# A change to a kernel

A Trainium2 kernel in raw Bass. Each change is traced through the code before it is run; then its result is given, and at the end why.

## The inputs

From the reference program:

~~~python
kernel_name = 'mk_metaformer_d2_conv_nhwc768_r4_6e9143'
~~~

The reference program's inputs, by name, type and shape:

~~~text
x: float32 [8, 16, 16, 192]
L0_conv_w_qkv: float32 [576, 192]
L0_conv_b_qkv: float32 [576]
L0_conv_w_proj: float32 [192, 192]
L0_conv_b_proj: float32 [192]
L0_ffn_Wg: float32 [32, 192]
L0_ffn_e_bias: float32 [32]
L0_ffn_W_gate_up: float32 [32, 192, 928]
L0_ffn_W_down: float32 [32, 464, 192]
L0_ffn_Wsg: float32 [192, 928]
L0_ffn_Wsu: float32 [192, 928]
L0_ffn_Wsd: float32 [928, 192]
L1_conv_Wq: float32 [192, 192]
L1_conv_bq: float32 [192]
L1_conv_Wk: float32 [192, 192]
L1_conv_bk: float32 [192]
L1_conv_Wv: float32 [192, 192]
L1_conv_bv: float32 [192]
L1_conv_Wo: float32 [192, 192]
L1_conv_bo: float32 [192]
L1_ffn_norm1_w: float32 [192]
L1_ffn_w_qkv: float32 [192, 288]
L1_ffn_w_out: float32 [192, 192]
L1_ffn_norm2_w: float32 [192]
L1_ffn_w_router: float32 [192, 16]
L1_ffn_w_gate_up: float32 [16, 192, 768]
L1_ffn_w_down: float32 [16, 384, 192]
~~~

## The kernel

This version passes the check below. Parts that the changes do not touch are left out, as marked.

~~~python
from contextlib import ExitStack
import numpy as np
import concourse.bass as bass
from concourse import mybir
P = 128
B, IMG, C = 8, 16, 192
NT = B * IMG * IMG // P
TOK = NT * P
NH, HD = 12, 16
WIN = 7
KC, KP = 2, C // 2
E0, I0, IS0, TOP0, CAP = 32, 464, 928, 6, 48
# ... lines 13 to 16 left out
SC = IS0 // DP0
E1, FF, NKV = 16, 384, 3
REP = NH // NKV
# ... lines 20 to 25 stand in the diff
DOWN_ROWS = ((0, 112), (112, DP0))
F32 = mybir.dt.float32
BF16 = mybir.dt.bfloat16
I32 = mybir.dt.int32
# ... lines 30 to 32 left out
AX = mybir.AxisListType.X
CF = {}
CB = {}
def _lay(table, items):
    at = 0
    for name, n in items:
        table[name] = (at, n)
# ... lines 40 to 46 stand in the diff
    f = np.zeros((P, NCF), np.float32)
    b = np.zeros((P, NCB), np.float32)
    p = np.arange(P)
    def put(arr, table, name, val):
        at, n = table[name]
        arr[:, at:at + n] = np.asarray(val, np.float32).reshape(P, n) if np.ndim(val) > 1 else val
    put(f, CF, "ident", np.eye(P))
    put(f, CF, "iota_slot", np.arange(CAP))
    put(f, CF, "iota_tok", np.arange(P))
    s = np.arange(2)[None, :, None] * P + p[:, None, None]
    inv = (1.0 / np.float32(10000.0) ** (np.arange(0, HD, 2, dtype=np.float32) / HD)).astype(np.float32)
    ang = (s.astype(np.float32) * inv[None, None, :]).astype(np.float32)
    put(f, CF, "cos", np.concatenate([np.cos(ang), np.cos(ang)], 2).reshape(P, -1))
    put(f, CF, "sin", np.concatenate([np.sin(ang), np.sin(ang)], 2).reshape(P, -1))
    put(f, CF, "tiles", np.arange(16) * P)
    put(f, CF, "sorted", np.arange(NSORT))
# ... lines 63 to 68 stand in the diff
    start = np.clip(np.arange(IMG) - WIN // 2, 0, IMG - WIN)
    m = np.zeros((P, 2, 2, KW0))
    for t, k0 in ((0, 0), (1, 2 * P - KW0)):
        q, k = t * P + p, k0 + np.arange(KW0)
# ... lines 73 to 75 left out
        m[:, t] = np.where(seen, 0.0, NEG)[:, None, :]
    put(b, CB, "mask_n", m.reshape(P, -1))
    w = np.where(p[:, None] // IMG == p[None] // IMG, 0.0, NEG)
    put(b, CB, "mask_w", np.tile(w, (1, 4)))
    c0 = np.where(p[:, None] >= p[None], 0.0, NEG)
    put(b, CB, "mask_c0", np.tile(c0, (1, 4)))
    k2 = np.arange(2 * P)
    put(b, CB, "mask_c1", np.tile(np.where(P + p[:, None] >= k2[None], 0.0, NEG), (1, 2)))
    put(b, CB, "tokinfo", np.stack([np.zeros(P), p, np.ones(P), np.ones(P), p, np.ones(P)], 1))
# ... lines 85 to 105 left out
def build(nc, d, out):
    ctx = ExitStack()
    with ctx:
        def sb(name, shape, dt=F32):
            return ctx.enter_context(nc.sbuf_tensor(name, shape, dt))
# ... lines 111 to 114 left out
        def cst(name):
            at, n = CF[name]
            return cf[:, at:at + n]
        def cstb(name, off=0, n=None):
            at, m = CB[name]
# ... lines 120 to 126 stand in the diff
        wqkv = sb("wqkv", [KP, KC, 3 * C])
        wproj = sb("wproj", [KP, KC, C])
        brow = sb("brow", [P, 4 * C])
# ... lines 130 to 134 left out
        wr1 = sb("wr1", [KP, KC, E1])
# ... lines 136 to 139 left out
        R = sb("R", [P, E1 * (GU1 + DN1)])
        gu1_all = R[0:KP, 0:E1 * GU1].rearrange("p (e k f) -> p e k f", e=E1, k=KC)
        dn1_all = R[:, E1 * GU1:E1 * (GU1 + DN1)].rearrange("p (e c f) -> p e c f", e=E1, c=DC1)
        low, high = [0], [E1 * (GU1 + DN1)]
        def carve(words, at_end):
# ... lines 145 to 151 left out
            return R[:, start:start + words]
# ... lines 153 to 160 left out
        slot_rows = R[:, rows_at:rows_at + NPAIR * ROW].rearrange("p (j c) -> p j c", j=NPAIR)
        pair_w = R[:, rows_at + C:rows_at + C + NPAIR * (ROW + 2)].rearrange("p (j c) -> p j c", j=NPAIR)[:, :, 0:2]
# ... lines 163 to 170 left out
        row0 = carve(2 * (C + E0), True).rearrange("p (t c) -> p t c", t=2)
# ... lines 172 to 197 left out
        ids_i = sb("ids_i", [P, NPAIR], I32)
        ids_rel = sb("ids_rel", [P, NPAIR])
        scratch = sb("scratch", [P, 16])
        h_words = sb("h_words", [P, 2 * I0])
        h_sb = h_words[:, :].rearrange("p (r f) -> p r f", r=2)
        tmp = h_words[:, 0:2 * C].rearrange("p (t c) -> p t c", t=2)
        u_sb = h_words[:, 2 * C:4 * C].rearrange("p (t c) -> p t c", t=2)
# ... lines 205 to 212 stand in the diff
        xsT = sb("xsT", [KP, 2, KC, P])
        wslot = sb("wslot", [P, NPAIR, 2])
        wsl = sb("wsl", [P, NPAIR])
        y_f = sb("y_f", [P, 2, C])
        counts = sb("counts", [P, 6, E1])
        cmp = sb("cmp", [P, E1, 16])
        cmp2 = sb("cmp2", [P, NSORT, E1])
        slot_g = sb("slot_g", [P, NT, E1])
        slots = sb("slots", [P, 2, NT])
# ... lines 222 to 227 stand in the diff
        GATE = [T0, T1, O0, O1, S0, S1]
# ... lines 229 to 236 stand in the diff
            if name not in S:
                S[name] = sem(name)
            return S[name]
# ... lines 240 to 254 left out
        for n in ("cf_loaded", "cb_loaded", "x0_loaded", "x_loaded", "wqkv_loaded", "wa_loaded", "wc_loaded",
                  "wf_loaded", "ffn1_loaded", "row_stored", "set",
                  "a_var", "a_rstd", "a_xn", "a_tn", "a_xT", "a_xTc", "a_logits", "a_expl", "a_mask", "a_pos",
                  "a_onehot", "a_ids", "a_gu", "a_silu", "a_h", "a_shared", "a_row", "a_link", "a_pool", "a_done",
                  "b_idf", "b_x", "b_rows_first", "b_rows_rest", "b_weights", "b_link", "b_done",
# ... lines 260 to 270 stand in the diff
            psem(n)
        block = ctx.enter_context(nc.Block())
        def settle():
            nc.vector.memset(scratch[:, 0:1], 0.0)
# ... lines 275 to 306 left out
        def split_qk(a, i, link):
# ... lines 308 to 314 left out
            def first():
# ... lines 316 to 326 left out
            def places_k():
                nc.vector.tensor_copy(part(1, 3, 2, 2), part(1, 0).to_broadcast([P, nk, 2, HD]))
                nc.vector.tensor_copy(part(1, 2, 2, 5), part(1, 1).to_broadcast([P, nk, 2, HD]))
                nc.vector.tensor_copy(one(1, 6), one(1, 4)).then_inc(psem("parts"), 1)
            return [first,
# ... lines 332 to 418 left out
        def attention_dve(dve, a, i, link, between={}):
# ... lines 420 to 435 left out
            for u in range(a.n + 4):
                if u < a.n:
# ... lines 438 to 440 left out
                    nc.vector.tensor_reduce(neg_max[:, u % 4, 0:g],
                                            SCORE[u % 4][:, 0:g * kw].rearrange("p (g k) -> p g k", g=g),
                                            AX, ALU.max, negate=True).then_inc(psem("max"), 1)
# ... lines 444 to 450 left out
        def attention_act(act, a, i, before={}):
# ... lines 452 to 478 left out
        def qk_copies_act(act, a, i):
            def step(n, h0, heads, bank):
                await_(act, a, "qkT", i, n + 1)
                nc.scalar.activation(qkT[:, h0:h0 + heads, :].rearrange("p h t -> p (h t)"),
                                     bank[:, :].bitcast(BF16)[:, 0:heads * 256], ACT.Copy,
                                     scale=float(HD) ** -0.5).then_inc(psem("qkTa"), 1)
# ... lines 485 to 491 left out
        def transpose_pair(pe, src):
            for t in range(2):
                for k in range(KC):
                    ins = nc.tensor.transpose(M0[0:KP, k * 256 + t * P:k * 256 + (t + 1) * P],
                                              src[:, t, 0:C].rearrange("p (f k) -> p k f", k=KC)[:, k, :], ident)
# ... lines 497 to 517 left out
        def conv_qkv_dve(dve, a, brow, i):
            for t, bank in qk_banks(a):
                await_(dve, a, "qkv", i, t + 1)
                nc.vector.tensor_tensor(qk.rearrange("p (s t h) e -> p s t (h e)", s=2, t=2)[:, :, t, :],
                                        bank[:, 0:2 * C].rearrange("p (s n) -> p s n", s=2),
                                        brow[:, 0:2 * C].rearrange("p (s n) -> p s n", s=2), ALU.add)\
# ... lines 524 to 528 left out
            for n, vt, src in parts:
                ins = nc.vector.tensor_tensor(v_sb[0:n, vt, :, 0:HD], src.rearrange("p (h e) -> p h e", e=HD),
                                              brow[0:n, 2 * C:3 * C].rearrange("p (h e) -> p h e", e=HD), ALU.add)
            ins.then_inc(psem("v"), 1)
        def turns(eng, n, body, first=0):
            with eng.Fori(first, n - 1) as i:
                body(i, True)
            body(n - 1, False)
        def tile_x(i, t):
            return x_all[:, bass.ds(2 * i + t, 1), :].rearrange("p a c -> p (a c)")
        def image_x(i):
            return x_all[:, bass.ds(2 * i, 2), :]
        def two(psum_cols):
            return psum_cols.rearrange("p (t c) -> p t c", t=2)
        def add_bias(link, i):
            link(nc.vector.tensor_tensor(image_x(i), image_x(i),
                                         brow[:, 3 * C:4 * C].unsqueeze(1).to_broadcast([P, 2, C]), ALU.add))
        def ln_stats(link, i, ready):
            settle()
            for t in range(2):
                (link if t else link.inc)(nc.vector.bn_stats(stats[:, t, :], tile_x(i, t)))
            settle()
# ... lines 551 to 553 left out
        def ln_apply(dst, i):
            for t in range(2):
                ins = nc.vector.tensor_scalar(dst[:, t, 0:C], tile_x(i, t), mean_var[:, t, 0:1], rstd[:, t:t + 1],
                                              ALU.subtract, ALU.mult)
# ... lines 558 to 560 left out
        dn1_d = d["L1_ffn_w_down"].rearrange("e (p c) f -> p e (c f)", c=DC1)
        gu0_d = d["L0_ffn_W_gate_up"].rearrange("(j r h) (p k) f -> r j p h (k f)", r=2, h=2, k=KC)
        dn0_d = d["L0_ffn_W_down"].rearrange("(j r h) (p c) f -> r j p h (c f)", r=2, h=2, c=DC0)
# ... lines 564 to 571 stand in the diff
        def _(sp):
            x_d = d["x"].rearrange("(n p) c -> p n c", p=P)
            sp.dma_start(x_all[:, 0:2, :], x_d[:, 0:2, :]).then_inc(s("x0_loaded"), 16)
            sp.dma_start(cf[:, :], d["cf"]).then_inc(s("cf_loaded"), 16)
            sp.dma_start(wqkv[:, :, :], chunked(d["L0_conv_w_qkv"])).then_inc(s("wqkv_loaded"), 16)
            sp.dma_start(brow[:, :], d["brow0"]).then_inc(s("wqkv_loaded"), 16)
            sp.dma_start(y0_words[:, 0:NCB], d["cb"]).then_inc(s("cb_loaded"), 16)
            sp.dma_start(x_all[:, 2:NT, :], x_d[:, 2:NT, :]).then_inc(s("x_loaded"), 16)
            for dst, src in ((wproj, chunked(d["L0_conv_w_proj"])),
                             (wg0, chunked(d["L0_ffn_Wg"])), (ebias, d["ebias"]),
                             (wsg, chunked(d["L0_ffn_Wsg"])), (wsu, chunked(d["L0_ffn_Wsu"]))):
                sp.dma_start(dst[:, :] if len(dst.shape) == 2 else dst[:, :, :], src).then_inc(s("wa_loaded"), 16)
            for p0, p1 in DOWN_ROWS:
                sp.dma_start(wsd[p0:p1, :, :], d["L0_ffn_Wsd"].rearrange("(c p) n -> p c n", p=DP0)[p0:p1, :, :])\
                    .then_inc(s("wa_loaded"), 16)
            def load_pair(jj, r):
                sp.dma_start(ring_gu[r].rearrange("p h k f -> p h (k f)"), gu0_d[r][jj]).then_inc(s(f"ring_gu{r}"), 16)
                for p0, p1 in DOWN_ROWS:
                    sp.dma_start(ring_dn[r].rearrange("p h c f -> p h (c f)")[p0:p1, :, :], dn0_d[r][jj][p0:p1, :, :])\
                        .then_inc(s(f"ring_dn{r}"), 16)
            for r in range(2):
                load_pair(0, r)
            for dst, src in ((wqkvf, chunked(d["L1_ffn_w_qkv"])), (wof, chunked(d["L1_ffn_w_out"])),
# ... lines 595 to 603 stand in the diff
                    .then_inc(s("row_stored"), 16)
            sp.wait_ge(s("a_done"), B + 1)
            for dst, src in ((wqkv, chunked(d["L1_conv_w"])), (wproj, chunked(d["L1_conv_Wo"])), (brow, d["brow1"])):
                sp.dma_start(dst[:, :] if len(dst.shape) == 2 else dst[:, :, :], src).then_inc(s("wc_loaded"), 16)
            with sp.Fori(1, NPAIR // 2) as jj:
                for r in range(2):
                    sp.wait_ge(s(f"b_gu{r}"), 2 * jj)
                    sp.dma_start(ring_gu[r].rearrange("p h k f -> p h (k f)"),
                                 gu0_d[r][bass.ds(jj, 1)].rearrange("a p h w -> (a p) h w"))\
                        .then_inc(s(f"ring_gu{r}"), 16)
                sp.wait_ge(s("b_y"), jj)
                for r in range(2):
                    for p0, p1 in DOWN_ROWS:
                        sp.dma_start(ring_dn[r].rearrange("p h c f -> p h (c f)")[p0:p1, :, :],
                                     dn0_d[r][bass.ds(jj, 1), p0:p1, :, :].rearrange("a p h w -> (a p) h w"))\
                            .then_inc(s(f"ring_dn{r}"), 16)
            sp.wait_ge(s("b_y"), NPAIR // 2)
            sp.dma_start(gu1_flat[:, 0:EARLY, :], gu1_d[:, 0:EARLY, :]).then_inc(s("ffn1_loaded"), 16)
            sp.wait_ge(s("c_done"), B)
# ... lines 623 to 632 stand in the diff
                sp.dma_start(o[:, n, :], x_all[:, n, :]).then_inc(s("stored"), 16)
            sp.wait_ge(s("stored"), 16 * NT)
        @block.gpsimd
        def _(pool):
            def root(link, src, eps):
                link(nc.gpsimd.tensor_tensor(rstd[:, :], src, cst("neg")[:, eps:eps + 2], ALU.add))
                return nc.gpsimd.tensor_tensor(rstd[:, :], rstd[:, :], cst("neg")[:, 0:2], ALU.pow)
# ... lines 640 to 653 left out
            turns(pool, B, a_body)
            pool.wait_ge(s("b_idf"), 1)
            pool.wait_ge(s("row_stored"), 16 * B + 16)
            for j in range(NPAIR):
                pool.indirect_dma_start(out=slot_rows[:, j, :], out_offset=None, in_=rows0[:, :],
                                        in_offset=bass.IndirectOffsetOnAxis(ids_i[:, j:j + 1], 0))\
                    .then_inc(s("b_rows_first" if j < 2 else "b_rows_rest"), 16)
            def b_x(jj):
                nc.gpsimd.tensor_copy(xs[:, :, :], slot_rows[:, bass.ds(2 * jj, 2), 0:C]).then_inc(s("b_x"), 1)
# ... lines 663 to 670 left out
            def c_onehot(link, i):
                for t in range(2):
                    nc.gpsimd.tensor_tensor(scratch[:, 9:10], cst("back"), cst("back"), ALU.add)
                    for j in range(NPAIR):
                        ins = nc.gpsimd.tensor_scalar(comb_s[:, t, j, :], cst("iota_tok"), ids_rel[:, j:j + 1], None,
# ... lines 676 to 678 left out
                    link(nc.gpsimd.tensor_tensor(ids_rel[:, :], ids_rel[:, :], cst("back").to_broadcast([P, NPAIR]),
                                                 ALU.add))
# ... lines 681 to 686 left out
            def c_body(i, more):
# ... lines 688 to 691 left out
                if more:
                    pool.wait_ge(s("c_comb"), 2 * i + 4)
                    c_root(link, "c_var", 2 * i + 3, mv, EPS6)
# ... lines 695 to 726 stand in the diff
                act.wait_ge(s("a_xT"), k)
                copy_pair(xnT).then_inc(s("a_xTc"), 1)
            a_head(0, 1)
# ... lines 730 to 745 left out
            turns(act, B, a_body)
# ... lines 747 to 751 left out
            nc.scalar.activation(xs[:, :, :], slot_rows[:, 0:2, 0:C], ACT.Copy).then_inc(s("b_x"), 1)
# ... lines 753 to 761 left out
            turns(act, NPAIR // 2, b_body)
# ... lines 763 to 768 left out
            def c_body(i, more):
                def squares(n):
                    act.wait_ge(s("c_u"), 2 * i + n + 1)
                    for t in range(2):
                        ins = nc.scalar.activation(tmp[:, t, :], u_sb[:, t, :], ACT.Square, scale=float(C) ** -0.5,
# ... lines 774 to 780 left out
                def router():
                    act.wait_ge(s("c_negmax"), i + 1)
                    for t in range(2):
                        ins = nc.scalar.activation(expl[:, t, 0:E1], M1[:, t * E1:(t + 1) * E1], ACT.Exp,
# ... lines 785 to 795 left out
            turns(act, B, c_body)
            def f_rows(n):
                act.wait_ge(s("f_xT"), n + 2)
# ... lines 799 to 801 left out
            def f_body(n, more):
                for r in range(2):
                    act.wait_ge(s(f"f_gu{r}"), 2 * n + 1)
                    nc.scalar.activation(h_sb[:, r, 0:FF], (S0, O0)[r][:, 0:FF], ACT.Silu)\
                        .then_inc(s(f"f_silu{r}"), 1)
                act.wait_ge(s("f_hT0"), n + 1)
                nc.scalar.activation(hTs[:, 0, 0:FF], PT[0][:, 0:FF], ACT.Copy).then_inc(s("f_hTc0"), 1)
                if more:
                    f_rows(n + 1)
            turns(act, NSORT // 2, f_body)
        @block.vector
        def _(dve):
            nc.vector.memset(v_sb[:, :, :, :], 1.0)
            nc.vector.memset(v_causal[:, :, :, :], 1.0)
            nc.vector.memset(choice[:, :, :, :], BIG)
            nc.vector.memset(before0[:, :], 0.0)
# ... lines 818 to 824 stand in the diff
                return (lambda: ln_stats(link, i, s("a_var")),
                        lambda: (dve.wait_ge(s("a_rstd"), k), ln_apply(xn, i).then_inc(s("a_xn"), 1)))
            link = Links(dve, s("a_link"), 0, A_FIRST)
            dve.wait_ge(s("cf_loaded"), 16)
            dve.wait_ge(s("x0_loaded"), 16)
            run(a_norm(link, 0, 1))
# ... lines 831 to 837 stand in the diff
            link.end()
            dve.wait_ge(s("set"), 1)
            nc.vector.memset(onehot[0][:, :, :], 0.0)
# ... lines 841 to 844 left out
            def a_tail(link, i):
                dve.wait_ge(s("a_shared"), i + 1)
                link(nc.vector.tensor_tensor(image_x(i), image_x(i), two(M0[:, 0:2 * C]), ALU.add))
                dve.wait_ge(s("a_ids"), i + 1)
                link(nc.vector.tensor_tensor(ids_acc[:, :, :], ids_acc[:, :, :],
                                             M1[:, 64:64 + 3 * NPAIR].rearrange("p (j n) -> p j n", n=3), ALU.add))
                link(nc.vector.tensor_scalar(tokinfo[:, :, 0], tokinfo[:, :, 0], 2.0, None, ALU.add))
                nc.vector.memset(scratch[:, 15:16], 0.0).then_inc(s("a_done"), 1)
            def a_body(i, more, first=False):
                link = Links(dve, s("a_link"), i, LINKS["A"])
                link.base = link.base + (A_FIRST if first else A_FIRST - A_TAIL)
                between = {} if first else {1: lambda: a_tail(link, i - 1)}
# ... lines 857 to 861 left out
                link(nc.vector.tensor_tensor(image_x(i), image_x(i), two(M1[:, 0:2 * C]), ALU.add))
# ... lines 863 to 865 left out
                ln_apply(row0, i).then_inc(s("a_tn"), 1)
# ... lines 867 to 870 left out
                link(nc.vector.tensor_scalar(sig[:, :, :], expl[:, :, :], 1.0, None, ALU.add))
                link(nc.vector.reciprocal(sig[:, :, :], sig[:, :, :]))
                link(nc.vector.tensor_tensor(choice[:, :, 0, 0:E0], sig[:, :, :],
                                             ebias[:, :].unsqueeze(1).to_broadcast([P, 2, E0]), ALU.add))
                n = E0 + 8 - TOP0
                settle()
                for t in range(2):
                    (link if t else link.inc)(nc.vector.max(top8[:, t, 0, :], choice[:, t, 0, 0:n]))
                settle()
# ... lines 880 to 884 left out
                link(nc.vector.tensor_tensor(expl[:, :, :], sig[:, :, :], mask[:, :, :], ALU.mult))
                link(nc.vector.tensor_reduce(wsum[:, :, 0], expl[:, :, :], AX, ALU.add))
                link(nc.vector.tensor_scalar(wsum[:, :, 0], wsum[:, :, 0], 1e-20, None, ALU.add))
                link(nc.vector.reciprocal(wsum[:, :, 1], wsum[:, :, 0]))
                for t in range(2):
                    ins = nc.vector.tensor_scalar(row0[:, t, C:C + E0], expl[:, t, :], wsum[:, t, 1:2], 2.5,
                                                  ALU.mult, ALU.mult)
                ins.then_inc(s("a_row"), 1)
                for c in range(SC):
                    dve.wait_ge(s("a_silu"), SC * i + c + 1)
                    nc.vector.tensor_tensor(hT[:, c, :], gate_act(c), GATE[c % 6][0:DP0, 256:512], ALU.mult)\
# ... lines 896 to 898 left out
                link(nc.vector.tensor_scalar(sig[:, :, :], mask[:, :, :], -4096.0, 4096.0, ALU.mult, ALU.add))
                dve.wait_ge(s("a_pos"), i + 1)
                link(nc.vector.tensor_tensor(pos[:, :, :], two(M1[:, 0:2 * E0]), sig[:, :, :], ALU.add))
                for t in range(2):
                    ins = nc.vector.tensor_tensor(onehot[t][:, :, 0:CAP],
                                                  cst("iota_slot").unsqueeze(1).to_broadcast([P, E0, CAP]),
                                                  pos[:, t, :].unsqueeze(2).to_broadcast([P, E0, CAP]), ALU.is_equal)
                ins.then_inc(s("a_onehot"), 1)
                for t in range(2):
                    link(nc.vector.tensor_tensor(before0[:, :], before0[:, :], mask_b[:, t, :], ALU.add))
                if not more:
                    a_tail(link, i)
                elif not first:
# ... lines 912 to 927 left out
            def b_body(jj, more):
# ... lines 929 to 941 left out
                nc.vector.memset(scratch[:, 14:15], 0.0).then_inc(s("b_yc"), 1)
# ... lines 943 to 973 left out
            def c_body(i, more):
# ... lines 975 to 981 left out
                nc.vector.memset(scratch[:, 13:14], 0.0).then_inc(s("c_u"), 1)
# ... lines 983 to 991 left out
                for t, bank in ((0, S0), (1, S1)):
# ... lines 993 to 995 left out
                    for wait, dst, tab in ((link.inc, rope_c, "cos"), (link, rope_s, "sin")):
                        wait(nc.vector.tensor_tensor(dst, raw, cst(tab)[:, t * HD:(t + 1) * HD].unsqueeze(1)
                                                     .to_broadcast([P, 15, HD]), ALU.mult))
                    h = HD // 2
                    for r0, h0, n in ((q0, 0, NH), (k0, NH, nk)):
# ... lines 1001 to 1003 left out
                        (link if h0 else link.inc)(nc.vector.tensor_tensor(qk[:, r0:r0 + n, h:HD], sn[:, :, 0:h],
                                                                           c[:, :, h:HD], ALU.add))
# ... lines 1006 to 1019 left out
                link(nc.vector.tensor_tensor(u_sb[:, :, :], u_sb[:, :, :], two(M1[:, 0:2 * C]), ALU.add))
                nc.vector.memset(scratch[:, 13:14], 0.0).then_inc(s("c_u"), 1)
                link(nc.vector.tensor_tensor(image_x(i), image_x(i), two(M1[:, 0:2 * C]), ALU.add))
# ... lines 1023 to 1025 left out
                dve.wait_ge(s("c_m"), i + 1)
                rms(1, row0, 4 * i + (5 if more else 4)).then_inc(s("c_mr"), 1)
                if more:
                    run(copies[1:])
                def highest_logit():
                    dve.wait_ge(s("c_logits"), i + 1)
                    nc.vector.tensor_reduce(wsum[:, :, 0], two(M1[:, 0:2 * E1]), AX, ALU.max, negate=True)\
                        .then_inc(s("c_negmax"), 1)
                q0 = E0 - E1
                def probabilities():
                    dve.wait_ge(s("c_expl"), i + 1)
                    link(nc.vector.reciprocal(wsum[:, :, 1], wsum[:, :, 1]))
                    for t in range(2):
                        (link if t else link.inc)(nc.vector.tensor_scalar(choice[:, t, 0, q0:E0], expl[:, t, 0:E1],
                                                                          wsum[:, t, 1:2], None, ALU.mult))
                def highest():
                    settle()
# ... lines 1043 to 1046 left out
                def strike():
                    settle()
# ... lines 1049 to 1053 left out
                def masks():
                    for k in range(2):
                        (link if k else link.inc)(nc.vector.tensor_scalar(
                            mask12_all[:, bass.ds(2 * i, 2), k, :], left[:, :, k, q0:E0], NEG / 2, None, ALU.is_le))
                def earlier():
                    for t in range(2):
                        link(nc.vector.tensor_tensor(before_all[:, bass.ds(2 * i + t + 1, 1), :],
                                                     before_all[:, bass.ds(2 * i + t, 1), :],
                                                     mask12_all[:, bass.ds(2 * i + t, 1), 0, :], ALU.add))
                def weights():
                    link(nc.vector.tensor_tensor(wsum[:, :, 0], top8[:, :, 0, 7], top8[:, :, 1, 7], ALU.add))
                    link(nc.vector.reciprocal(wsum[:, :, 1], wsum[:, :, 0]))
                    for k in range(2):
                        ins = nc.vector.tensor_tensor(w12_all[:, bass.ds(2 * i, 2), k], top8[:, :, 1 - k, 7],
                                                      wsum[:, :, 1], ALU.mult)
# ... lines 1069 to 1076 left out
            turns(dve, B, c_body)
            done = [0]
            def elink(ins):
# ... lines 1080 to 1085 stand in the diff
                                          cst("tiles").unsqueeze(1).to_broadcast([P, E1, 16]), ALU.is_gt))
            elink(nc.vector.tensor_reduce(counts[:, 1, :], cmp[:, :, :], AX, ALU.add))
            elink(nc.vector.tensor_copy(counts[:, 2, :], counts[:, 1, :]))
            cur, step = 2, 1
            while step < E1:
                nxt = 5 - cur
                elink(nc.vector.tensor_copy(counts[:, nxt, 0:step], counts[:, cur, 0:step]))
                elink(nc.vector.tensor_tensor(counts[:, nxt, step:E1], counts[:, cur, step:E1],
                                              counts[:, cur, 0:E1 - step], ALU.add))
                cur, step = nxt, 2 * step
            elink(nc.vector.tensor_tensor(counts[:, 4, :], counts[:, cur, :], counts[:, 1, :], ALU.subtract))
            elink(nc.vector.tensor_scalar(counts[:, 5, :], counts[:, 4, :], float(P), None, ALU.mult))
            elink(nc.vector.tensor_tensor(slot_g[:, :, :], T0[:, 0:NT * E1].rearrange("p (n e) -> p n e", e=E1),
                                          counts[:, 5, :].unsqueeze(1).to_broadcast([P, NT, E1]), ALU.add))
            elink(nc.vector.tensor_tensor(cmp[:, :, :], slot_g[:, :, :], mask12_all[:, :, 1, :], ALU.mult))
            elink(nc.vector.tensor_reduce(slots[:, 0, :], cmp[:, :, :], AX, ALU.add))
            elink(nc.vector.tensor_tensor(cmp[:, :, :], slot_g[:, :, :], mask12_all[:, :, 0, :], ALU.mult))
# ... lines 1103 to 1115 stand in the diff
                    nc.vector.tensor_tensor(h_sb[:, r, 0:FF], h_sb[:, r, 0:FF], (S1, O1)[r][:, 0:FF], ALU.mult)\
# ... lines 1117 to 1136 stand in the diff
            pe.wait_ge(s("wqkv_loaded"), 32)
            def a_head(i):
# ... lines 1139 to 1143 left out
            pe.wait_ge(s("set"), 1)
# ... lines 1145 to 1148 left out
            def a_body(i, more):
# ... lines 1150 to 1152 left out
                transpose_pair(pe, row0).then_inc(s("a_tT"), 1)
# ... lines 1154 to 1159 left out
                for c in range(SC):
# ... lines 1161 to 1166 left out
                    for half, w in ((0, wsg), (1, wsu)):
                        for k in range(KC):
                            ins = nc.tensor.matmul(GATE[c % 6][0:DP0, half * 256:(half + 1) * 256],
# ... lines 1170 to 1203 left out
            turns(pe, B, a_body)
            pe.wait_ge(s("a_done"), B + 1)
            def b_rows(jj):
                pe.wait_ge(s("b_x"), jj + 1)
                for r in range(2):
                    for k in range(KC):
                        ins = nc.tensor.transpose(M0[0:KP, r * 256 + k * P:r * 256 + (k + 1) * P],
                                                  xs[:, r, :].rearrange("p (f k) -> p k f", k=KC)[:, k, :], ident)
# ... lines 1212 to 1248 left out
            turns(pe, NPAIR // 2, b_body)
# ... lines 1250 to 1271 left out
            def c_body(i, more):
# ... lines 1273 to 1294 left out
                transpose_pair(pe, row0).then_inc(s("c_xT"), 1)
                def logits():
                    pe.wait_ge(s("c_xTc"), 3 * i + (4 if more else 3))
                    for t in range(2):
                        for k in range(KC):
                            ins = nc.tensor.matmul(M1[:, t * E1:(t + 1) * E1], xnT[:, k, t * P:(t + 1) * P],
# ... lines 1301 to 1307 left out
            turns(pe, B, c_body)
            pe.wait_ge(s("c_done"), B)
            tri, ones = cstb("tri"), cstb("ones")
            for n in range(NT):
                nc.tensor.matmul(T0[:, n * E1:(n + 1) * E1], tri, mask12_all[:, n, 0, :], start=True, stop=False)
                nc.tensor.matmul(T0[:, n * E1:(n + 1) * E1], ones, before_all[:, n, :], start=False, stop=True)
            nc.tensor.matmul(T1[:, 0:E1], ones, before_all[:, NT, :], start=True, stop=True).then_inc(s("e_pos"), 1)
            pe.wait_ge(s("e_tiles"), 1)
            pe.wait_ge(s("ffn1_loaded"), 16 * 3)
            def f_rows(n):
                for r in range(2):
# ... lines 1319 to 1325 stand in the diff
                        for r in range(2)]
            def f_gate_up(n, expert):
                pe.wait_ge(s("f_xTc"), n + 1)
                for r in range(2):
                    for part, bank in enumerate(((S0, S1), (O0, O1))[r]):
                        for k in range(KC):
                            ins = nc.tensor.matmul(bank[:, 0:FF], xsT[:, r, k, :],
                                                   gu1_all[:, bass.ds(expert[r], 1), k, part * FF:(part + 1) * FF]
                                                   .rearrange("p a f -> p (a f)"),
                                                   start=(k == 0), stop=(k == KC - 1))
                        ins.then_inc(s(f"f_gu{r}"), 1)
            f_rows(0)
            f_gate_up(0, experts(0))
            def f_body(n, more):
                expert = experts(n)
                if more:
                    following = experts(n + 1)
                for r in range(2):
                    pe.wait_ge(s(f"f_h{r}"), n + 1)
                    for c in range(DC1):
                        ins = nc.tensor.transpose(PT[r][:, c * P:(c + 1) * P],
                                                  h_sb[:, r, 0:FF].rearrange("p (f c) -> p c f", c=DC1)[:, c, :], ident)
                    ins.then_inc(s(f"f_hT{r}"), 1)
                    if r == 0 and more:
                        f_rows(n + 1)
                pe.wait_ge(s("f_yc"), n + 1)
                for r in range(2):
                    pe.wait_ge(s(f"f_hTc{r}"), n + 1)
                    for c in range(DC1):
                        ins = nc.tensor.matmul(M1[:, r * C:(r + 1) * C], hTs[:, r, c * P:(c + 1) * P],
                                               dn1_all[:, bass.ds(expert[r], 1), c, :].rearrange("p a f -> p (a f)"),
                                               start=(c == 0), stop=(c == DC1 - 1))
                ins.then_inc(s("f_y"), 1)
                if more:
                    f_gate_up(n + 1, following)
            turns(pe, NSORT // 2, f_body)
SHAPES = {"x": (TOK, C), "cf": (P, NCF), "cb": (P, NCB), "L0_conv_w_qkv": (C, 3 * C), "L0_conv_w_proj": (C, C),
# ... lines 1363 to 1365 left out
          "L1_ffn_w_out": (C, C), "norm_w": (P, 2 * C), "L1_ffn_w_router": (C, E1),
          "L1_ffn_w_gate_up": (E1, C, 2 * FF), "L1_ffn_w_down": (E1, FF, C)}
def kernel(**inputs):
# ... lines 1369 to 1371 left out
    a = {k: np.asarray(v) for k, v in inputs.items()}
    cf, cb = constants()
    def rows(*vs):
        return np.ascontiguousarray(np.broadcast_to(np.concatenate(vs)[None], (P, sum(len(v) for v in vs))))
    even_odd = np.concatenate([np.arange(0, HD, 2), np.arange(1, HD, 2)])
    order = [h * HD + even_odd for h in range(NH + NKV)] + [np.arange((NH + NKV) * HD, (NH + 2 * NKV) * HD)]
    data = {
        "x": a["x"].reshape(TOK, C), "cf": cf, "cb": cb,
# ... lines 1380 to 1383 left out
        "L1_conv_w": np.concatenate([a["L1_conv_Wq"], a["L1_conv_Wk"], a["L1_conv_Wv"]], 1),
        "L1_conv_Wo": a["L1_conv_Wo"],
        "brow1": rows(np.concatenate([a["L1_conv_bq"], a["L1_conv_bk"], a["L1_conv_bv"]]), a["L1_conv_bo"]),
        "L1_ffn_w_qkv": a["L1_ffn_w_qkv"][:, np.concatenate(order)], "L1_ffn_w_out": a["L1_ffn_w_out"],
# ... lines 1388 to 1392 left out
    for name, shape in SHAPES.items():
        v = np.ascontiguousarray(data[name])
        assert v.shape == shape, (name, v.shape)
        arrays[f"in_{name}"] = v
        d[name] = nc.dram_tensor(f"in_{name}", v.shape, _mybir.dt.from_np(v.dtype), kind="ExternalInput").ap()
    out = nc.dram_tensor("out_x", (TOK, C), F32, kind="ExternalOutput").ap()
# ... lines 1399 to 1401 left out
~~~

## The check

Each version is built for the chip and then run in the instruction-level simulator with its race detector on. The run must end, and the outputs must be finite and agree with the reference within bounds. A version can fail by a data race, a semaphore race, a deadlock, NaN or inf, wrong values, a read of memory that it has not written, or a refusal by the build. The simulator fills memory that was never written with NaN and refuses most reads of bytes that still belong to an earlier tile.

## Change 1, to the kernel above

~~~diff
--- before.py
+++ after.py
@@ -20,6 +20,7 @@
 DC1 = FF // P
 NSORT = 2 * TOK // P + E1
 KW0 = 11 * IMG
+ROW1 = C + 2
 BIG = 3.0e38
 NEG = -1.0e30
 RING = 2
@@ -40,7 +41,7 @@
         at += n
     return at
 NCF = _lay(CF, [("ident", P), ("iota_slot", CAP), ("iota_tok", P), ("cos", 2 * HD), ("sin", 2 * HD),
-                ("tiles", 16), ("sorted", NSORT), ("half", 2), ("neg", 6), ("back", 1)])
+                ("tiles", 16), ("sorted", NSORT), ("half", 2), ("neg", 6), ("back", 1), ("place", NT + 2), ("experts", E1)])
 NCB = _lay(CB, [("identb", P), ("tri", P), ("ones", P), ("mask_n", 4 * KW0), ("mask_w", 512),
                 ("mask_c0", 512), ("mask_c1", 512), ("tokinfo", 6)])
 def constants():
@@ -63,6 +64,8 @@
     put(f, CF, "half", np.stack([p < SLOT, p >= SLOT], 1))
     put(f, CF, "neg", np.repeat([-0.5, 1e-6, 1e-5], 2))
     put(f, CF, "back", -P)
+    put(f, CF, "place", np.arange(NT + 2)[None, :] * P + p[:, None])
+    put(f, CF, "experts", 1 + np.arange(E1))
     put(b, CB, "identb", np.eye(P))
     put(b, CB, "tri", (p[:, None] < p[None, :]))
     put(b, CB, "ones", 1.0)
@@ -120,7 +123,7 @@
             return cb[:, at + off:at + off + (n if n is not None else m - off)]
         ident = cst("ident")
         x_all = sb("x_all", [P, NT, C])
-        m_all = sb("m_all", [P, NT, C])
+        m_all = sb("m_all", [P, NT, ROW1])
         mask12_all = sb("mask12_all", [P, NT, 2, E1], BF16)
         before_all = sb("before_all", [P, NT + 1, E1], BF16)
         w12_all = sb("w12_all", [P, NT, 2])
@@ -205,8 +208,9 @@
         hTs_words = sb("hTs_words", [P, 2 * 4 * P])
         hTs = hTs_words[:, :].rearrange("p (r t) -> p r t", r=2)
         qk = hTs_words[:, 0:4 * NH * HD].rearrange("p (r e) -> p r e", e=HD)
-        xs_words = sb("xs_words", [P, 2 * C])
-        xs = xs_words[:, :].rearrange("p (r c) -> p r c", r=2)
+        xs_words = sb("xs_words", [P, 2 * ROW1])
+        xs = xs_words[:, 0:2 * C].rearrange("p (r c) -> p r c", r=2)
+        xf = xs_words[:, :].rearrange("p (r c) -> p r c", r=2)
         rope_c = xs_words[:, 0:15 * HD].rearrange("p (h e) -> p h e", e=HD)
         rope_s = sb("rope_s", [P, 15, HD])[:, :, :]
         v_causal = sb("v_causal", [P, 2, NKV, HD + 1])
@@ -222,6 +226,12 @@
         slots_i = sb("slots_i", [P, 2, NT], I32)
         tile_e = sb("tile_e", [P, NSORT])
         tile_ei = sb("tile_ei", [P, NSORT], I32)
+        empty = cmp2[:, :, :].rearrange("p a b -> p (a b)")[:, 0:2 * ROW1].rearrange("p (r c) -> p r c", r=2)
+        place_i = sb("place_i", [P, 2], I32)
+        places = sb("places", [P, NSORT])
+        place_f = sb("place_f", [P, 2])
+        tile_n = sb("tile_n", [P, NSORT])
+        y_back = R[:, 0:2 * NT * C].rearrange("p (k n c) -> p k n c", k=2, n=NT)
         BK = [ctx.enter_context(nc.psum_tensor(f"bank{j}", [P, 512], F32)) for j in range(8)]
         S0, S1, T0, T1, O0, O1, M0, M1 = BK
         SCORE, PT, OB, COMB = [S0, S1, M0, M1], [T0, T1], [O0, O1], [T0, M1]
@@ -229,8 +239,8 @@
         def gate_act(c):
             return probs[0:DP0, (c % 6) // 2, (c % 2) * 256:(c % 2) * 256 + 256]
         rows0 = nc.dram_tensor("rows0", [TOK, C + E0], F32)
-        sorted_x = nc.dram_tensor("sorted_x", [NSORT * P, C], F32)
-        sorted_y = nc.dram_tensor("sorted_y", [NSORT * P, C], F32)
+        sorted_x = nc.dram_tensor("sorted_x", [NSORT * P, ROW1], F32)
+        token_y = nc.dram_tensor("token_y", [2 * TOK + 2 * P, C], F32)
         rows0_t = rows0[:, :].rearrange("(i t p) c -> i p t c", t=2, p=P)
         S = {}
         def s(name):
@@ -260,11 +270,12 @@
                   "c_onehot", "c_comb", "c_link", "c_var", "c_u", "c_ss", "c_rstd", "c_xn", "c_xT", "c_xTc",
                   "c_mr", "a_tT", "a_tTc", "b_xT", "b_xTc", "b_y", "b_yc", "f_xT", "f_xTc", "f_y", "f_yc", "f_stored",
                   "c_logits", "c_negmax", "c_expl", "c_pool", "c_m", "c_done",
-                  "e_pos", "e_link", "e_slots", "e_tiles", "scattered", "zeroed", "g_link", "g_out", "stored"):
+                  "e_pos", "e_link", "e_slots", "e_tiles", "scattered", "zeroed", "f_place", "f_second", "e_empty", "g_link", "g_out", "stored",
+                  "back0", "back1", "back2", "back3"):
             s(n)
         for r in range(2):
             for n in ("ring_gu", "ring_dn", "b_gu", "b_silu", "b_h", "b_hT", "b_hTc",
-                      "f_loaded", "f_gu", "f_silu", "f_h", "f_hT", "f_hTc", "g_got", "g_used"):
+                      "f_loaded", "f_gu", "f_silu", "f_h", "f_hT", "f_hTc"):
                 s(f"{n}{r}")
         for n in ("qkv", "read", "parts", "v", "qkT", "qkTa", "qkTd", "scores", "max", "exp", "pt", "pta", "ptd", "pv",
                   "norm", "oT", "oTc", "proj"):
@@ -564,8 +575,8 @@
         gu1_flat = R[0:KP, 0:E1 * GU1].rearrange("p (e w) -> p e w", e=E1)
         dn1_flat = R[:, E1 * GU1:E1 * (GU1 + DN1)].rearrange("p (e w) -> p e w", e=E1)
         sx = sorted_x[:, :].rearrange("(n r p) c -> r n p c", r=2, p=P)
-        sy = sorted_y[:, :].rearrange("(n r p) c -> n p r c", r=2, p=P)
-        ZEROS = C // E1
+        ty = [token_y[k * TOK:(k + 1) * TOK, :].rearrange("(n p) c -> p n c", p=P) for k in range(2)]
+        BACK = 4
         def chunked(w):
             return w.rearrange("(p k) n -> p k n", k=KC)
         @block.sync
@@ -595,9 +606,9 @@
                              (norm_w, d["norm_w"]), (wr1, chunked(d["L1_ffn_w_router"]))):
                 sp.dma_start(dst[:, :, :], src).then_inc(s("wf_loaded"), 16)
             sp.wait_ge(s("set"), 1)
-            for z in range(ZEROS):
-                sp.dma_start(sorted_x[:, :].rearrange("(p a) c -> p (a c)", p=P)[:, z * NSORT * E1:(z + 1) * NSORT * E1],
-                             cmp2[:, :, :].rearrange("p a b -> p (a b)")).then_inc(s("zeroed"), 16)
+            for r in range(2):
+                sp.dma_start(sx[r].rearrange("n p c -> p n c"), empty[:, r, :].unsqueeze(1).to_broadcast([P, NSORT // 2, ROW1]))\
+                    .then_inc(s("zeroed"), 16)
             with sp.Fori(0, B) as i:
                 sp.wait_ge(s("a_row"), i + 1)
                 sp.dma_start(rows0_t[bass.ds(i, 1), :, :, :].rearrange("a p t c -> (a p) t c"), row0)\
@@ -623,10 +634,18 @@
             sp.wait_ge(s("c_m"), B + 1)
             sp.dma_start(gu1_flat[:, EARLY:E1, :], gu1_d[:, EARLY:E1, :]).then_inc(s("ffn1_loaded"), 16)
             sp.dma_start(dn1_flat[:, :, :], dn1_d).then_inc(s("ffn1_loaded"), 16)
+            sp.wait_ge(s("scattered"), 16 * 2 * NT)
             with sp.Fori(0, NSORT // 2) as n:
-                sp.wait_ge(s("f_yc"), n + 2)
-                sp.dma_start(sy[bass.ds(n, 1)].rearrange("a p r c -> (a p) r c"), y_f[:, :, :])\
-                    .then_inc(s("f_stored"), 16)
+                sp.wait_ge(s("f_xT"), n + 1)
+                sp.wait_ge(s("f_place"), n + 1)
+                for r in range(2):
+                    sp.dma_start(xf[:, r, :], sx[r][bass.ds(n, 1)].rearrange("a p c -> (a p) c"))\
+                        .then_inc(s(f"f_loaded{r}"), 16)
+            sp.wait_ge(s("f_stored"), 32 * (NSORT // 2))
+            for b in range(BACK):
+                n0, n1 = b * NT // BACK, (b + 1) * NT // BACK
+                for k in range(2):
+                    sp.dma_start(y_back[:, k, n0:n1, :], ty[k][:, n0:n1, :]).then_inc(s(f"back{b}"), 16)
             o = out.rearrange("(n p) c -> p n c", p=P)
             for n in range(NT):
                 sp.wait_ge(s("g_out"), n + 1)
@@ -695,32 +714,22 @@
                     c_onehot(link, i + 2)
                 c_root(link, "c_ss", 2 * i + 2, ss, EPS6)
                 pool.wait_ge(s("c_mr"), i + 1)
-                nc.gpsimd.tensor_copy(m_all[:, bass.ds(2 * i, 2), :], row0[:, :, 0:C]).then_inc(s("c_m"), 1)
+                nc.gpsimd.tensor_copy(m_all[:, bass.ds(2 * i, 2), 0:C], row0[:, :, 0:C]).then_inc(s("c_m"), 1)
             turns(pool, B, c_body)
             pool.wait_ge(s("e_slots"), 1)
             pool.wait_ge(s("c_m"), B + 1)
-            pool.wait_ge(s("zeroed"), 16 * ZEROS)
+            pool.wait_ge(s("zeroed"), 32)
             for n in range(NT):
                 for k in range(2):
                     pool.indirect_dma_start(out=sorted_x[:, :],
                                             out_offset=bass.IndirectOffsetOnAxis(slots_i[:, k, n:n + 1], 0),
                                             in_=m_all[:, n, :], in_offset=None).then_inc(s("scattered"), 16)
-            pool.wait_ge(s("scattered"), 16 * 2 * NT)
             with pool.Fori(0, NSORT // 2) as n:
-                for r in range(2):
-                    pool.wait_ge(s("f_xT"), n + 1)
-                    pool.dma_start(xs[:, r, 0:C], sx[r][bass.ds(n, 1)].rearrange("a p c -> (a p) c"))\
-                        .then_inc(s(f"f_loaded{r}"), 16)
-            pool.wait_ge(s("f_stored"), 16 * (NSORT // 2) + 16)
-            for n in range(NT):
-                r = n % 2
-                if n >= 2:
-                    pool.wait_ge(s(f"g_used{r}"), n // 2)
-                for k in range(2):
-                    pool.indirect_dma_start(out=(xs[:, r, 0:C], y_f[:, r, :])[k], out_offset=None,
-                                            in_=sorted_y[:, :],
-                                            in_offset=bass.IndirectOffsetOnAxis(slots_i[:, k, n:n + 1], 0))\
-                        .then_inc(s(f"g_got{r}"), 16)
+                pool.wait_ge(s("f_yc"), n + 2)
+                for r in range(2):
+                    pool.indirect_dma_start(out=token_y[:, :],
+                                            out_offset=bass.IndirectOffsetOnAxis(place_i[:, r:r + 1], 0),
+                                            in_=y_f[:, r, :], in_offset=None).then_inc(s("f_stored"), 16)
         @block.scalar
         def _(act):
             def a_head(i, k):
@@ -818,7 +827,7 @@
             nc.vector.memset(before_all[:, 0, :], 0.0)
             nc.vector.memset(ids_acc[:, :, :], 0.0)
             ahead = [("a_done", 1), ("c_m", 1), ("row_stored", 16), ("b_yc", 1), ("f_xT", 1), ("f_yc", 1),
-                     ("f_stored", 16)]
+                     ("f_place", 1)]
             for n, (name, by) in enumerate(ahead):
                 nc.vector.memset(scratch[:, n + 1:n + 2], 0.0).then_inc(s(name), by)
             def a_norm(link, i, k):
@@ -831,7 +840,10 @@
             dve.wait_ge(s("cb_loaded"), 16)
             nc.vector.tensor_copy(cb[:, :], y0_words[:, 0:NCB])
             nc.vector.tensor_copy(tokinfo[:, :, :], y0_words[:, CB["tokinfo"][0]:NCB].rearrange("p (t n) -> p t n", t=2))
-            nc.vector.memset(cmp2[:, :, :], 0.0).then_inc(s("set"), 1)
+            nc.vector.tensor_copy(m_all[:, :, C], cst("place")[:, 0:NT])
+            nc.vector.memset(empty, 0.0).then_inc(s("e_empty"), 1)
+            dve.wait_ge(s("e_empty"), 1)
+            nc.vector.tensor_copy(empty[:, :, C], cst("place")[:, NT:NT + 2]).then_inc(s("set"), 1)
             dve.wait_ge(s("wqkv_loaded"), 32)
             conv_qkv_dve(dve, NEIGH, brow, 0)
             run(split_qk(NEIGH, 0, link))
@@ -1080,6 +1092,9 @@
                 done[0] += 1
                 ins.then_inc(s("e_link"), 1)
                 dve.wait_ge(s("e_link"), done[0])
+            elink(nc.vector.tensor_tensor(cmp[:, :, :], mask12_all[:, :, 0, :],
+                                          cst("experts").unsqueeze(1).to_broadcast([P, NT, E1]), ALU.mult))
+            elink(nc.vector.tensor_reduce(m_all[:, :, C + 1], cmp[:, :, :], AX, ALU.add))
             dve.wait_ge(s("e_pos"), 1)
             elink(nc.vector.tensor_copy(counts[:, 0, :], T1[:, 0:E1]))
             elink(nc.vector.tensor_tensor(cmp[:, :, :], counts[:, 0, :].unsqueeze(2).to_broadcast([P, E1, 16]),
@@ -1103,13 +1118,21 @@
             elink(nc.vector.tensor_reduce(slots[:, 1, :], cmp[:, :, :], AX, ALU.add))
             elink(nc.vector.tensor_tensor(slots[:, 1, :], slots[:, 1, :], slots[:, 0, :], ALU.subtract))
             nc.vector.tensor_copy(slots_i[:, :, :], slots[:, :, :]).then_inc(s("e_slots"), 1)
-            dve.wait_ge(s("zeroed"), 16 * ZEROS)
+            dve.wait_ge(s("zeroed"), 32)
             elink(nc.vector.tensor_tensor(cmp2[:, :, :], counts[:, cur, :].unsqueeze(1).to_broadcast([P, NSORT, E1]),
                                           cst("sorted").unsqueeze(2).to_broadcast([P, NSORT, E1]), ALU.is_le))
             elink(nc.vector.tensor_reduce(tile_e[:, :], cmp2[:, :, :], AX, ALU.add))
             elink(nc.vector.tensor_scalar(tile_e[:, :], tile_e[:, :], float(E1 - 1), None, ALU.min))
             nc.vector.tensor_copy(tile_ei[:, :], tile_e[:, :]).then_inc(s("e_tiles"), 1)
-            def f_body(n, more):
+            elink(nc.vector.tensor_scalar(tile_n[:, :], tile_e[:, :], 1.0, None, ALU.add))
+            def f_body(n, more, first=False):
+                for r in range(2):
+                    dve.wait_ge(s(f"f_loaded{r}"), 16 * n + 16)
+                nc.vector.tensor_tensor(place_f[:, :], xf[:, :, C + 1], tile_n[:, bass.ds(2 * n, 2)], ALU.not_equal)\
+                    .then_inc(s("f_second"), 1)
+                dve.wait_ge(s("f_second"), n + 1)
+                nc.vector.scalar_tensor_tensor(places[:, bass.ds(2 * n, 2)], place_f[:, :], float(TOK), xf[:, :, C],
+                                               ALU.mult, ALU.add).then_inc(s("f_place"), 1)
                 for r in range(2):
                     dve.wait_ge(s(f"f_silu{r}"), n + 1)
                     dve.wait_ge(s(f"f_gu{r}"), 2 * n + 2)
@@ -1117,20 +1140,24 @@
                         .then_inc(s(f"f_h{r}"), 1)
                 dve.wait_ge(s("f_hT1"), n + 1)
                 nc.vector.tensor_copy(hTs[:, 1, 0:FF], PT[1][:, 0:FF]).then_inc(s("f_hTc1"), 1)
+                if not first:
+                    dve.wait_ge(s("f_stored"), 32 * n)
+                dve.wait_ge(s("f_place"), n + 2)
+                nc.vector.tensor_copy(place_i[:, :], places[:, bass.ds(2 * n, 2)])
                 dve.wait_ge(s("f_y"), n + 1)
-                dve.wait_ge(s("f_stored"), 16 * n + 16)
                 nc.vector.tensor_copy(y_f[:, :, :], two(M1[:, 0:2 * C])).then_inc(s("f_yc"), 1)
-            turns(dve, NSORT // 2, f_body)
-            for n in range(NT):
-                r = n % 2
-                dve.wait_ge(s(f"g_got{r}"), 32 * (n // 2 + 1))
-                nc.vector.scalar_tensor_tensor(x_all[:, n, :], xs[:, r, 0:C], w12_all[:, n, 0:1], x_all[:, n, :],
-                                               ALU.mult, ALU.add).then_inc(s("g_link"), 1)
-                dve.wait_ge(s("g_link"), n + 1)
-                nc.vector.scalar_tensor_tensor(x_all[:, n, :], y_f[:, r, :], w12_all[:, n, 1:2], x_all[:, n, :],
-                                               ALU.mult, ALU.add).then_inc(s("g_out"), 1)
-                dve.wait_ge(s("g_out"), n + 1)
-                nc.vector.memset(scratch[:, 12:13], 0.0).then_inc(s(f"g_used{r}"), 1)
+            f_body(0, True, True)
+            turns(dve, NSORT // 2, f_body, first=1)
+            for b in range(BACK):
+                dve.wait_ge(s(f"back{b}"), 32)
+                n0, n1 = b * NT // BACK, (b + 1) * NT // BACK
+                for k in range(2):
+                    for n in range(n0, n1):
+                        ins = nc.vector.scalar_tensor_tensor(x_all[:, n, :], y_back[:, k, n, :], w12_all[:, n, k:k + 1],
+                                                             x_all[:, n, :], ALU.mult, ALU.add)
+                        ins.then_inc(s("g_out" if k else "g_link"), 1)
+                    if k == 0:
+                        dve.wait_ge(s("g_link"), n1)
         @block.tensor
         def _(pe):
             pe.wait_ge(s("cf_loaded"), 16)
@@ -1319,7 +1346,7 @@
                     pe.wait_ge(s(f"f_loaded{r}"), 16 * n + 16)
                     for k in range(KC):
                         ins = nc.tensor.transpose(M0[0:KP, r * 256 + k * P:r * 256 + (k + 1) * P],
-                                                  xs[:, r, 0:C].rearrange("p (f k) -> p k f", k=KC)[:, k, :], ident)
+                                                  xf[:, r, 0:C].rearrange("p (f k) -> p k f", k=KC)[:, k, :], ident)
                 ins.then_inc(s("f_xT"), 1)
             def experts(n):
                 return [pe.value_load(tile_ei[0:1, bass.ds(2 * n + r, 1)], min_val=0, max_val=E1 - 1)
~~~

### Trace

1. The hunks in order.
 - Constants: `ROW1 = C + 2` = 194; CF gains "place" (NT+2 = 18 columns) and "experts" (16), each with a `put`.
 - Buffers: `m_all` rows widen to 194. `xs_words` becomes 388 words with views `xs` and `xf`. `empty` is a view of `cmp2`. New are `place_i`, `places`, `place_f`, `tile_n`, and `y_back` over R.
 - DRAM: `sorted_x` is 194 wide; `token_y` [4352, 192] replaces `sorted_y`.
 - Semaphores: adds `f_place`, `f_second`, `e_empty`, `back0..3`; drops `g_got`, `g_used`.
 - SP: two fill DMAs, the `xf` loads, the read-back.
 - Pool: `m_all` copy bounded to `0:C`, no tile loads, scatter of `y_f` into `token_y`.
 - DVE: `ahead` list, setup writes, first-expert column, `tile_n`, place arithmetic, new final sum.
 - PE: transposes read `xf`.

2. Sizes. NT = 8*16*16/128 = 16, TOK = 2048, NSORT = 32+16 = 48. "place" is `np.arange(18)[None,:]*P + p[:,None]`, shape (128, 18), matching its width; "experts" has 16. `empty` takes 388 of `cmp2`'s 768 words. The printed SBUF growth is about 0.7 KiB per partition, small, and no total can be formed. Semaphores grow by 3.

3. Setup of the fill source. DVE does `memset(empty, 0.0).then_inc(s("e_empty"), 1)`, waits 1, then copies place columns 16 and 17 into `empty[:, :, C]` and increments `set`. Column C+1 stays 0. SP waits `set` 1 and sends two DMAs, each [128, 24, 194], covering both r halves of 6144 rows. The source repeats with step 0, which the Trainium skill allows for a source. `zeroed` reaches 32; Pool waits 32 before scattering and DVE waits 32 before overwriting `cmp2`. The count matches.

4. Who writes all 194 words of `m_all`? Words 0..191: Pool's `c_m` copy. Word 192: DVE at setup, from `cf` after `cf_loaded`. Word 193: `tensor_reduce(m_all[:, :, C + 1], ...)` through `elink`, waited before `e_slots` is incremented. Pool waits `e_slots` 1 and `c_m` B+1 = 9 (one ahead plus 8). Could `y0_words`, whose definition is left out, alias `m_all`? The combining work runs in phase c for later images while `c_m` is filling `m_all`, so such an alias would already break the passing kernel. No unwritten word is scattered.

5. Do the row numbers come out right? `mask12_all[:, :, 0, :]` times 1..16, summed, gives 1 + first expert. `tile_n` is `tile_e` + 1. For a slot in the first expert's tile, `not_equal` gives 0, so the place is token t. In the second expert's tile it gives 1: t + 2048. A filler row carries 0, never equal to 1..16, with word C = 2048 + 128r + p: the result is 4096 + 128r + p, at most 4351, inside 4352 rows. All values are exact in fp32. The operand order of `scalar_tensor_tensor` matches its other use: `place_f * TOK + xf[:, :, C]`. Tiles past the end are clamped to expert 15 and hold filler only.

6. Repeated destinations? Inside one scatter filler rows differ by p and real rows are unique. r=0 and r=1 use different filler blocks. Between n and n+1 the same filler rows return. At n=1 DVE waits `f_stored` 32 before `f_yc` becomes 3, and Pool waits `f_yc` 3 before scattering n=1. For n=12 it waits 384, exactly the 24 scatters of 0..11; for n=23, 736. Successive stores are thus ordered, and `y_f` and `place_i` are rewritten only after their readers finish.

7. The `place_i` copy carries no increment. DVE is strict FIFO by the Trainium skill, but a same-engine read still needs a wait. Its reader is Pool, behind the `f_yc` increment of the later `y_f` copy on the same queue. Its own input `places` is covered by `dve.wait_ge(s("f_place"), n + 2)`. The ahead increment gives 1, trip 0 gives 2, so n+2 = 2 is met by that trip. `place_f` is covered by `f_second` n+1, and `tile_n` by `elink`.

8. `xf` reuse. Load 0 needs `f_xT` 1 and `f_place` 1, both ahead, after `scattered` 512 = 16*32. Load 1 needs `f_xT` 2 (PE transposed tile pair 0) and `f_place` 2 (DVE read words C and C+1). Load 23 needs 24 of each. Both readers are released before each overwrite. Older users of `xs_words` (`xs`, `rope_c`) precede `e_slots`, hence `scattered`.

9. Is there a cycle? PE in trip 0 does `f_rows(1)` between `f_hT0` and `f_hT1`. That needs load 1, hence `f_place` 2, which DVE gives at the head of trip 0, before its `f_h` work. DVE then waits `f_hT1` 1, free once the transposes pass. The wait `f_stored` 32n depends on Pool's stores of trip n-1, whose `f_yc` has already been incremented. `turns(..., first=1)` runs 1..22, then 23. Pool and SP run 24 trips. SP finally waits 32*24 = 768, the sum of all stores. No cycle appears.

10. `y_back` covers words 0..6143 of R, on top of gate/up weights. Are those still being read? `f_stored` 768 needs the last `f_yc`, so the last `f_y`, which PE reaches after all gate/up matmuls. The ffn1 loads were waited by PE at 48. Ordered. All rows 0..4095 of `token_y` are written, since each token owns exactly two slots.

11. Final sum. `back{b}` 32 is both k loads for the block. For b=0 DVE issues k=0 for n 0..3, waits `g_link` 4, then k=1 with `g_out` 1..4; b=3 waits `g_link` 16. Weight `w12_all[:, n, k:k+1]` pairs with first/second halves as step 5 built them. SP waits `g_out` n+1 in the same order.

12. The riskiest access is the scatter into `token_y` through `place_i`, with `xf` reloaded beside it. It is closed by `f_yc` n+2 with `f_stored` 32n, and by the `f_xT` / `f_place` pair on SP. What remains are unseen totals of memory and semaphores. The forecast is a pass.

Verdict before the run: it passes the check (chance of passing: 87 in 100).

### Result

The version produced NaN or inf.

~~~text
NonfiniteError: token_y has 98304 nan elements, 100%
~~~

## Trying a fix

The message counts 98304 elements = 512 * 192, all NaN: the size of one `ty[k][:, n0:n1, :]` read-back of four token tiles, so a whole block of `token_y` was never written. Step 5 misread the masks. `slots[:, 0, :]` comes from `mask12_all[:, :, 1, :]`, and `slots[:, 1, :]` from mask 0 with `slots[:, 0, :]` subtracted, so mask 0 marks both experts and mask 1 only the one of slot 0. The new product of `mask12_all[:, :, 0, :]` with "experts" therefore puts (1 + e) + (1 + f) in word C + 1. That exceeds both 1 + e and 1 + f, so `not_equal` gives 1 for both copies, every place is t + 2048, and rows 0 to 2047 stay unwritten. The column needs mask 1, which also pairs half 0 with `w12_all[:, n, 0:1]`, as before the change.

~~~diff
--- before.py
+++ after.py
@@ -1093,5 +1093,5 @@
                 ins.then_inc(s("e_link"), 1)
                 dve.wait_ge(s("e_link"), done[0])
-            elink(nc.vector.tensor_tensor(cmp[:, :, :], mask12_all[:, :, 0, :],
+            elink(nc.vector.tensor_tensor(cmp[:, :, :], mask12_all[:, :, 1, :],
                                           cst("experts").unsqueeze(1).to_broadcast([P, NT, E1]), ALU.mult))
             elink(nc.vector.tensor_reduce(m_all[:, :, C + 1], cmp[:, :, :], AX, ALU.add))
~~~

With mask 1 the word C + 1 is 1 + e for the expert of slot 0. Its copy lands at t, the other at t + 2048, and filler still goes to 4096 and above. All 4096 rows that the read-back takes are then written, each once. No wait, count or size changes. The remaining risk is a second fault in the final sum, which the NaN stopped before it ran; its waits recount correctly, so a pass is likely. Chance of passing: 93 in 100.

The patched version passed the check.

The run confirms the reading: with mask 1 in the product, the read-back no longer meets NaN and the outputs agree with the reference. The patched version was not run on a chip. The patch cures the fault and gives up nothing; no wait is added and no other printed line needs the same edit. The try's "every place is t + 2048" holds for real rows only: filler rows go to 4096 and above.

## Why change 1 failed

What an index of `mask12_all` holds is settled by the lines that already consume it. `slots[:, 0, :]` is summed from mask 1 alone, and the sum from mask 0 has `slots[:, 0, :]` subtracted before it serves as `slots[:, 1, :]`. A tag that is compared with one tile's expert must name one expert. Before the change no tag existed: each result was gathered through `slots_i[:, k, n:n + 1]`, which kept the two experts apart. A chip would be harmed: the same arithmetic leaves the first half stale and sends both results of a token to one row.

The trace in hindsight. Step 5 went wrong: "`mask12_all[:, :, 0, :]` times 1..16, summed, gives 1 + first expert." It gave index 0 the meaning of the first expert without checking the slot lines, where `slots[:, 1, :], slots[:, 0, :], ALU.subtract` makes sense only if mask 0 covers both. Its next claim, "For a slot in the first expert's tile, `not_equal` gives 0, so the place is token t", is false for the same reason: the comparison gives 1 there too, and the place is t + 2048. The position matmuls agree: they use mask 0 and `before_all`, which accumulates it, since every token must be counted for both experts.

Step 10's "All rows 0..4095 of `token_y` are written, since each token owns exactly two slots" is false: the two slots existed, but both mapped to one row. Step 11's pairing of weights "as step 5 built them" inherits the error, and step 12 looked for the risk of the scatter in its synchronisation, while its computed row numbers decided the case. Trying one token with two experts, say 3 and 5, gives tag 10 against tile values 4 and 6.

To carry over. When a change reuses an existing mask to compute a scatter destination, establish what each index holds from the lines that already consume it, then run one real element through to the row number and check that every row read back later gets a writer.
